# A change to a kernel

A Trainium2 kernel in Tile for eight cores. Each change is traced through the code before it is run; then its result is given, and at the end why.

## The inputs

From the reference program:

~~~python
kernel_name = 'mk_seq_postln_d2_jaxref_r8_e1020f'
~~~

The reference program's inputs, by name, type and shape, before any split over the cores:

~~~text
L0_attn_x: bfloat16 [16, 512, 128]
L0_attn_k1: bfloat16 [16, 128]
L0_attn_k2: bfloat16 [16, 128]
L0_attn_k3: bfloat16 [16, 128]
L0_attn_a1: bfloat16 [16, 64, 1]
L0_attn_a2: bfloat16 [16, 64, 1]
L0_attn_b1: bfloat16 [16, 64, 1]
L0_attn_b2: bfloat16 [16, 64, 1]
L0_attn_c: bfloat16 [16, 64, 1]
L0_attn_value_weight: bfloat16 [16, 128, 64]
L0_attn_output_weight: bfloat16 [16, 128, 64]
L0_ffn_Wr: bfloat16 [128, 8]
L0_ffn_br: bfloat16 [8]
L0_ffn_W1: bfloat16 [8, 128, 256]
L0_ffn_b1: bfloat16 [8, 256]
L0_ffn_W2: bfloat16 [8, 256, 128]
L0_ffn_b2: bfloat16 [8, 128]
L1_attn_Wqkv: bfloat16 [384, 128]
L1_attn_Wout: bfloat16 [128, 128]
L1_attn_Wpos: bfloat16 [16, 4]
L1_attn_coeffs: bfloat16 [4, 101]
L1_ffn_gate_w: bfloat16 [8, 128]
L1_ffn_shared_gate: bfloat16 [256, 128]
L1_ffn_shared_up: bfloat16 [256, 128]
L1_ffn_shared_down: bfloat16 [128, 256]
L1_ffn_r_gate: bfloat16 [8, 256, 128]
L1_ffn_r_up: bfloat16 [8, 256, 128]
L1_ffn_r_down: bfloat16 [8, 128, 256]
~~~

## The kernel

This version passes the check below. Parts that the changes do not touch are left out, as marked.

~~~python
import numpy as np
import concourse.bass as bass
from concourse import mybir
BF = mybir.dt.bfloat16
FH = mybir.dt.float16
F32 = mybir.dt.float32
ACT = mybir.ActivationFunctionType
OP = mybir.AluOpType
AX = mybir.AxisListType
def input_shard_spec():
    c8 = ("core_a", "core_b", "hbm")
    return {
# ... lines 13 to 18 left out
    }
def _pos_matrix():
    proto = np.linspace(0.0, 1.0, 64).astype(np.float32)
    d = np.abs(np.arange(-511, 513))
    d[-1] = 511
    rel = d.astype(np.float32) / np.float32(511)
    idx = np.clip(np.round(rel * np.float32(63)).astype(np.int64), 0, 63)
    m = np.zeros((64, 1024), np.float32)
    for t in range(64):
        k = idx - t
        m[t] = np.where(k >= 0, proto[np.maximum(k, 0)], 0.0)
    return m.astype(np.float16)
def kernel(tc, ins, outs):
    nc = tc.nc
# ... lines 33 to 39 stand in the diff
        tc.tile_pool(name="dr", bufs=1, space=bass.MemoryType.DRAM) as drp,
    ):
        def const(shape, dt, name):
            return cst.tile(shape, dt, name=name, tag=name)
        def work(shape, dt, name, bufs=2):
            return wrk.tile(shape, dt, name=name, tag=name, bufs=bufs)
        def pw(shape, dt, name):
            return ps.tile(shape, dt, name=name, tag="w", bufs=2)
        def pq(shape, dt, name):
            return ps.tile(shape, dt, name=name, tag="qk", bufs=2)
        def py(shape, dt, name):
            return ps.tile(shape, dt, name=name, tag="y", bufs=1)
        def pv(shape, dt, name):
            return ps.tile(shape, dt, name=name, tag="pv", bufs=1)
        class Stream:
            def __init__(self, name, big, y):
                self.n, self.big, self.y = name, big, y
                self.p = pq if big else pw
            def w(self, shape, dt, name, bufs=1):
                return wrk.tile(shape, dt, name=name, tag=name + self.n, bufs=bufs)
        ident = const([128, 128], BF, "ident")
        iotf = wrk.tile([128, 512], F32, name="iotf", tag="th", bufs=2)
        tri = const([128, 512], BF, "tri")
        identh = const([128, 128], FH, "identh")
        ones1 = const([128, 128], BF, "ones1")
        iw = const([128, 4, 8], F32, "iw")
        pcol = const([128, 1], F32, "pcol")
        mhalf = const([128, 4], F32, "mhalf")
        cblk = const([128, 2], FH, "cblk")
        warm = const([128, 1], F32, "warm")
        b1p = const([128, 256], BF, "b1p")
        b2 = const([128, 128], BF, "b2")
        qz = [const([128, 16, 256], BF, f"qz{i}") for i in range(2)]
        va = [const([128, 4, 16, 9], BF, f"va{i}") for i in range(2)]
        def consts():
            G.memset(ident[:], 1.0)
            G.affine_select(out=ident[:], in_=ident[:], pattern=[[-1, 128]], compare_op=OP.is_equal, fill=0.0, base=0, channel_multiplier=1)
            G.iota(iotf[:], [[1, 512]], base=0, channel_multiplier=0, allow_small_or_imprecise_dtypes=True)
            G.memset(tri[:], 1.0)
            G.affine_select(out=tri[:], in_=tri[:], pattern=[[1, 512]], compare_op=OP.is_ge, fill=0.0, base=0, channel_multiplier=-1)
            G.iota(iw[:], [[0, 4], [-1, 8]], base=8, channel_multiplier=0, allow_small_or_imprecise_dtypes=True)
# ... lines 81 to 90 left out
        xb = [const([128, 4, 128], BF, f"x{b}") for b in range(2)]
# ... lines 92 to 102 left out
        def first_loads():
# ... lines 104 to 106 left out
            Q.dma_start(out=vw[:], in_=ins["L0_attn_value_weight"].rearrange("h w a -> w h a"))
            for i in range(3):
                Q.dma_start(out=kraw[16 * i : 16 * i + 16, :], in_=ins[f"L0_attn_k{i + 1}"][:, :])
            Q.dma_start(out=xb[1][:], in_=xin[1].rearrange("(t p) w -> p t w", p=128))
            Q.dma_start(out=owr[:], in_=ins["L0_attn_output_weight"].rearrange("h w a -> w h a"))
        def small_loads():
            G.dma_start(out=cf[:], in_=ins["L1_attn_coeffs"][:, 0:64])
            G.dma_start(out=wpT[:], in_=ins["L1_attn_Wpos"].rearrange("h f -> f h"), allow_slow_non_contiguous=True)
            G.dma_start(out=pm[:], in_=posm[:, :])
            G.dma_start(out=wr[:], in_=ins["L0_ffn_Wr"][:, :])
            G.dma_start(out=br[:], in_=ins["L0_ffn_br"][None, :])
            G.dma_start(out=b1r, in_=ins["L0_ffn_b1"][:, :])
            G.dma_start(out=b2[0:8, :], in_=ins["L0_ffn_b2"][:, :])
        w1 = const([128, 8, 128, 2], BF, "w1")
        w2 = const([128, 8, 2, 128], BF, "w2")
# ... lines 122 to 127 left out
        def load_w():
            Q.dma_start(out=w1[:], in_=ins["L0_ffn_W1"].rearrange("e d (p c) -> d e p c", c=2))
            Q.dma_start(out=w2[:], in_=ins["L0_ffn_W2"].rearrange("e (p c) d -> p e c d", c=2))
            Q.dma_start(out=wqr[:], in_=ins["L1_attn_Wqkv"].rearrange("(k p) d -> p k d", p=128))
            Q.dma_start(out=wor[:], in_=ins["L1_attn_Wout"][:, :])
            Q.dma_start(out=gwr[:], in_=ins["L1_ffn_gate_w"][:, :])
        def load_ffn1():
            Q.dma_start(out=graw[:, 0:8], in_=ins["L1_ffn_r_gate"].rearrange("e (p c) h -> p e c h", c=2))
            Q.dma_start(out=graw[:, 8], in_=ins["L1_ffn_shared_gate"].rearrange("(p c) h -> p c h", c=2))
            Q.dma_start(out=uraw[:, 0:8], in_=ins["L1_ffn_r_up"].rearrange("e (p c) h -> p e c h", c=2))
            Q.dma_start(out=uraw[:, 8], in_=ins["L1_ffn_shared_up"].rearrange("(p c) h -> p c h", c=2))
            Q.dma_start(out=draw[:, 0:8], in_=ins["L1_ffn_r_down"].rearrange("e h (p c) -> h e p c", c=2))
            Q.dma_start(out=draw[:, 8], in_=ins["L1_ffn_shared_down"].rearrange("h (p c) -> h p c", c=2))
        def evac(dst, src, eng):
            if eng is S:
                S.copy(dst, src)
            else:
                eng.tensor_copy(dst, src)
        def transposes(dst, srcs, ncol, eng=V, scale=None):
# ... lines 147 to 153 stand in the diff
                    S.activation(dst[:, i : i + m, :], p[:, 0:m, :], ACT.Copy, scale=scale)
                else:
                    evac(dst[:, i : i + m, :], p[:, 0:m, :], eng)
                yield
        kT = const([128, 48], BF, "kT")
        owT = const([128, 8, 128], BF, "owT")
        def prep_ow():
            v = wrk.tile([128, 64, 16], BF, name="owp", tag="sl", bufs=2)
            G.tensor_copy(v[:], owr[:].rearrange("w h a -> w a h"))
            return transposes(owT, [v[:, 8 * k : 8 * k + 8, :].rearrange("p a h -> p (a h)") for k in range(8)], 128, S)
        eb = const([128, 16, 896], BF, "eb")
        fdr = drp.tile([16, 1024], BF, name="fdr")
        def prep_pos():
            wps = pw([64, 16], F32, "wps")
            T.matmul(wps[:], lhsT=cf[:], rhs=wpT[:], start=True, stop=True)
            wc = const([64, 16], FH, "wc")
            V.tensor_copy(wc[:], wps[:])
            fsb = wrk.tile([16, 1024], BF, name="fsb", tag="hr", bufs=1)
            for i in range(2):
                fps = pw([16, 512], F32, "fps")
                T.matmul(fps[:], lhsT=wc[:], rhs=pm[:, 512 * i : 512 * i + 512], start=True, stop=True)
                S.activation(fsb[:, 512 * i : 512 * i + 512], fps[:], ACT.Exp)
            Q.dma_start(out=fdr[:], in_=fsb[:])
        def load_eb():
            for h in range(16):
                a = fdr[h, 0:1023]
                src = bass.AP(a.tensor, a.offset, [[1, 128], [1, 896]])
                Q.dma_start(out=eb[:, h, :], in_=src)
# ... lines 182 to 193 stand in the diff
        gT = const([128, 18, 128], BF, "gT")
        uT = const([128, 18, 128], BF, "uT")
        dT = const([128, 18, 128], BF, "dT")
        def prep_ffn1():
# ... lines 198 to 215 stand in the diff
                e = eng[t % len(eng)]
                if e is S:
# ... lines 218 to 227 stand in the diff
        vst = [wrk.tile([128, 4, 64, 16], BF, name=f"vs{b}", tag=("xm", "vs1")[b], bufs=1) for b in range(2)]
        vs = [[vst[b][:, t] for t in range(4)] for b in range(2)]
        x0T = [const([128, 512], BF, f"x0T{b}") for b in range(2)]
        x2T = [const([128, 512], FH, f"x2T{b}") for b in range(2)]
# ... lines 232 to 238 stand in the diff
                T.matmul(z[:, t, :], lhsT=xT[:, 128 * t : 128 * t + 128], rhs=kT[:], start=True, stop=True)
            V.tensor_copy(zs[b][:, :, 0:16], z[:, :, 0:16])
            V.tensor_scalar(zs[b][:, :, 16:48], z[:, :, 16:48], 20.0, -20.0, OP.min, OP.max)
            V.tensor_tensor(zc[b][:, 1], zs[b][:, :, 16:32], zs[b][:, :, 32:48], OP.subtract)
            yield
        def l0v(c, b, engines):
            xT = x0T[b]
            for t in range(4):
                p = c.p([128, 16, 64], F32, "vp")
                for h in (0, 8):
                    T.matmul(p[:, h : h + 8, :], lhsT=xT[:, 128 * t : 128 * t + 128], rhs=vw[:, h : h + 8, :], start=True, stop=True)
                evac(vs[b][t], p[:].rearrange("p h a -> p a h"), engines[t])
                yield
        zc = [const([128, 2, 4, 16], F32, f"zc{b}") for b in range(2)]
        cr = [const([128, 2, 4, 16], BF, f"cr{b}") for b in range(2)]
        p2c = const([128, 4, 8, 2], F32, "p2c")
        def l0c(b, gv):
            z = zs[b][:, :, 0:16].rearrange("p t (r h) -> p t r h", h=2)
            for t in range(4):
                V.tensor_tensor(zc[b][:, 0, t].rearrange("p (r h) -> p r h", h=2), z[:, t], gv[:, 0, t], OP.add)
# ... lines 259 to 262 left out
            S.activation(cr[b][:], zc[b][:], ACT.Exp)
        class L0b:
            def __init__(self, b, y):
                self.b = b
                tag, n = (("msk", 1), ("pr", 6))[b]
                if b == 0:
                    cva = wrk.tile([128, 4, 64, 16], BF, name="cv", tag=tag, bufs=n)
                    self.cvs = [cva[:, t] for t in range(4)]
                else:
                    self.cvs = [wrk.tile([128, 64, 16], BF, name=f"cv{t}", tag=tag, bufs=n)[:] for t in range(4)]
                self.yf, self.o, self.p = y, {}, {}
            def den(self):
                c = cr[self.b]
                self.dp = pw([128, 4, 16], F32, "den")
# ... lines 277 to 281 left out
            def recip(self):
# ... lines 283 to 290 left out
                for u in range(4):
                    for j in range(2):
                        T.matmul(rdp[:, 128 * u : 128 * u + 128], lhsT=rdr[:, j, u].rearrange("p a h -> p (a h)"), rhs=ident[:], start=(j == 0), stop=(j == 1))
                self.rden = work([128, 512], F32, "rden")
                S.copy(self.rden[:], rdp[:])
            def cv(self, t):
                V.tensor_tensor(self.cvs[t], vs[self.b][t], cr[self.b][:, 0, t : t + 1, :].to_broadcast([128, 64, 16]), OP.mult)
            def rv(self, t, eng):
                eng.tensor_tensor(vs[self.b][t], vs[self.b][t], cr[self.b][:, 1, t : t + 1, :].to_broadcast([128, 64, 16]), OP.mult)
            def res(self):
                self.y = self.yf([128, 4, 128], F32, "y0")
                for t in range(4):
                    T.matmul(self.y[:, t, :], lhsT=x0T[self.b][:, 128 * t : 128 * t + 128], rhs=ident[:], start=(t == 0), stop=False, skip_group_check=True)
            def cum(self, k):
                self.p[k] = p = pq([128, 2, 512], F32, "cum")
                for j in range(2):
                    kk = 2 * k + j
                    for t in range(4):
                        T.matmul(p[:, j, 128 * t : 512], lhsT=self.cvs[t][:, 8 * kk : 8 * kk + 8, :], rhs=tri[:, 0 : 512 - 128 * t],
                                 start=(t == 0), stop=False, skip_group_check=True)
                    for t in range(4):
                        T.matmul(p[:, j, 128 * t : 128 * t + 128], lhsT=vs[self.b][t][:, 8 * kk : 8 * kk + 8, :], rhs=ident[:],
                                 start=False, stop=(t == 3), skip_group_check=True)
            def omul(self, k):
                self.o[k] = o = work([128, 2, 512], BF, "o0", bufs=3)
                V.tensor_tensor(o[:], self.p[k][:], self.rden[:].unsqueeze(1).to_broadcast([128, 2, 512]), OP.mult)
            def ymm(self, k):
                for j in range(2):
                    for t in range(4):
                        T.matmul(self.y[:, t, :], lhsT=self.o[k][:, j, 128 * t : 128 * t + 128], rhs=owT[:, 2 * k + j, :],
                                 start=False, stop=(2 * k + j == 7), skip_group_check=True)
        def argmax8(c, l, nt):
            mx = c.w([128, 4], F32, "mx")
            V.tensor_reduce(mx[:, 0:nt], l[:, 0:nt, :], AX.X, OP.max)
            eq = c.w([128, 4, 8], F32, "eq")
            V.tensor_tensor(eq[:, 0:nt], l[:, 0:nt], mx[:, 0:nt].unsqueeze(2).to_broadcast([128, nt, 8]), OP.is_equal)
            V.tensor_tensor(eq[:, 0:nt], eq[:, 0:nt], iw[:, 0:nt], OP.mult)
            m2 = c.w([128, 4], FH, "m2")
            V.tensor_reduce(m2[:, 0:nt], eq[:, 0:nt], AX.X, OP.max)
            return mx, m2
        def bcast_T(c, col, nt, name):
            p = c.p([128, 512], F32, name)
# ... lines 333 to 527 stand in the diff
            ev_ = work([128, 8, 256], BF, "ev", bufs=2)
            with tc.collective(replica_groups=[list(range(8))], shared_outs=[ev_[:]], sems=1) as cc:
                (recv,) = cc.sems
                cc.remote_dma_broadcast_einops(ev_[:], fin[:, 0:nt].rearrange("p t w -> p (t w)"), remote_sem=recv, repeat="R p f -> S p R f")
                cc.wait_inc(recv, 16, acquire=[ev_[:]])
            o = out.rearrange("(r b) (t p) w -> b t p r w", b=2, p=128)[b]
            e = ev_[:].rearrange("p r (t w) -> t p r w", t=nt)
            pending.extend((o[t0 + t], e[t]) for t in range(nt))
        def flush(engines):
            for i, (o, e) in enumerate(pending):
                engines[i % len(engines)].dma_start(out=o, in_=e)
            pending.clear()
        def drive(main, side, k, drain=True):
            for _ in main:
                for _ in range(k):
                    next(side, None)
            if drain:
                for _ in side:
                    pass
        def run(g):
            for _ in g:
                pass
        def chain(*gs):
            for g in gs:
                yield from g
        x1 = [const([128, 4, 128], FH, f"x1_{b}") for b in range(2)]
        x2 = [const([128, 4, 128], FH, f"x2_{b}") for b in range(2)]
# ... lines 555 to 574 stand in the diff
            T.transpose(abp[:], sraw[:], ident[0:5, 0:5])
            abf = const([128, 5], F32, "abf")
            V.tensor_scalar(abf[:, 0:4:2], abp[:, 0:4:2], float(1.0 / (511.0 * TWOPI)), None, OP.mult)
            V.tensor_scalar(abf[:, 1:4:2], abp[:, 1:4:2], float(1.0 / TWOPI), None, OP.mult)
            small_loads()
            lx = l0x(B, 0)
            sinv = []
            for f in range(2):
                sarg = wrk.tile([128, 512], F32, name="sarg", tag="pr", bufs=6)
                skk = wrk.tile([128, 512], F32, name="skk", tag="pr", bufs=6)
                sv = wrk.tile([128, 512], FH, name="sinv", tag="o0", bufs=3)
                V.tensor_scalar(sarg[:], iotf[:], abf[:, 2 * f : 2 * f + 1], abf[:, 2 * f + 1 : 2 * f + 2], OP.mult, OP.add)
                V.tensor_scalar(skk[:], sarg[:], MAGIC, None, OP.add)
                V.scalar_tensor_tensor(skk[:], skk[:], MAGIC, sarg[:], OP.subtract, OP.subtract)
                S.activation(sv[:], skk[:], ACT.Sin, scale=float(-TWOPI))
                sinv.append(sv)
                if f == 0:
                    next(lx)
                    V.tensor_copy(cblk[0:64, 0:1], abp[0:64, 4:5])
                    V.tensor_copy(cblk[64:128, 1:2], abp[64:128, 4:5])
            S.activation(warm[:], warm[:], ACT.Exp)
            run(transposes(kT[:].rearrange("p (o k) -> p o k", o=1), [kraw[:]], 48))
            lx1 = l0x(B, 1)
            lv = l0v(A, 0, [S, V, S, V])
            next(lv)
            pps = pw([128, 4, 2, 2], F32, "pps")
            for f in range(2):
                for t in range(4):
                    T.matmul(pps[:, t, f, :], lhsT=sinv[f][:, t * 128 : t * 128 + 128], rhs=cblk[:], start=True, stop=True)
# ... lines 604 to 606 left out
            with tc.collective(replica_groups=[list(range(8))], shared_outs=[gat[:]], sems=1) as cc:
                (recv,) = cc.sems
                cc.remote_dma_broadcast_einops(gat[:], mine[:], remote_sem=recv, repeat="R p f -> S p R f")
# ... lines 610 to 612 left out
            next(lx)
            next(lx1)
# ... lines 615 to 621 left out
            b0, b1 = L0b(0, py), L0b(1, pv)
            b0.den()
            b0.cv(0)
            b0.rv(0, G)
            b0.recip()
            b0.cv(1)
            next(lv1)
            next(lv1)
            b0.rv(1, G)
            b0.cv(2)
            b0.cv(3)
            run(ow)
            b0.rv(2, V)
            b0.rv(3, V)
            next(lv1)
            next(lv1)
            b1.den()
            for t in range(2):
                b1.cv(t)
                b1.rv(t, G)
            b0.res()
            b0.cum(0)
# ... lines 644 to 647 left out
            b0.cum(1)
            b0.omul(0)
            b0.ymm(0)
            b1.cv(2)
            b1.rv(2, G)
            b0.cum(2)
            b0.omul(1)
            b1.cv(3)
            b1.rv(3, G)
            b0.ymm(1)
            b1.recip()
            b0.cum(3)
            b0.omul(2)
            b0.ymm(2)
            b1.res()
# ... lines 663 to 669 stand in the diff
                    G.memset(qz[i][:, h : h + 8], 0.0)
        def l0_rest():
            for k in range(1, 4):
# ... lines 673 to 712 stand in the diff
~~~

## The check

Each version is built for the chip and then run in the instruction-level simulator with its race detector on. The run must end, and the outputs must be finite and agree with the reference within bounds. A version can fail by a data race, a semaphore race, a deadlock, NaN or inf, wrong values, a read of memory that it has not written, or a refusal by the build. The simulator fills memory that was never written with NaN and refuses most reads of bytes that still belong to an earlier tile. Tile gives a tile its slot at its first write; tiles of one tag take their slots in the order in which the code first writes them, while other ready work may be reordered; a deadlock over slots is found when the kernel is built.

## Change 1, to the kernel above

~~~diff
--- before.py
+++ after.py
@@ -33,7 +33,7 @@
     out = outs[0]
     V, S, G, T, Q = nc.vector, nc.scalar, nc.gpsimd, nc.tensor, nc.sync
     with (
-        tc.manual_schedule(engines={mybir.EngineType.SP}),
+        tc.manual_schedule(),
         tc.sbuf_pool(name="cst", bufs=1) as cst,
         tc.sbuf_pool(name="wrk", bufs=2) as wrk,
         tc.psum_pool(name="ps", bufs=2) as ps,
@@ -147,7 +147,7 @@
             n = len(srcs)
             for i in range(0, n, 4):
                 m = min(4, n - i)
-                p = pw([128, 4, ncol], BF, "tps")
+                p = pq([128, 4, ncol], BF, "tps")
                 for j in range(m):
                     T.transpose(p[:, j, :], srcs[i + j], ident[0:ncol, 0:ncol])
                 if scale is not None:
@@ -182,12 +182,12 @@
         wT = const([128, 4, 128], BF, "wT")
         gwT = const([128, 8], BF, "gwT")
         def prep_attn1():
-            p = pw([128, 4, 128], BF, "tps")
+            p = pq([128, 4, 128], BF, "tps")
             for j in range(3):
                 T.transpose(p[:, j, :], wqr[:, j, :], ident[:])
             T.transpose(p[:, 3, :], wor[:], ident[:])
             S.copy(wT[:], p[:])
-            p2 = pw([128, 8], BF, "gwp")
+            p2 = pq([128, 8], BF, "gwp")
             T.transpose(p2[:], gwr[:], ident[0:8, 0:8])
             S.copy(gwT[:], p2[:])
             yield
@@ -198,18 +198,28 @@
             yield from transposes(gT, [graw[:, i // 2, i % 2, :] for i in range(18)], 128, S)
             yield from transposes(uT, [uraw[:, i // 2, i % 2, :] for i in range(18)], 128, S)
             yield from transposes(dT, [draw[:, i // 2, :, i % 2] for i in range(18)], 128, scale=0.5)
-        def layernorm(c, s, o, nt, eng):
+        def layernorm(c, s, o, nt, eng, mp=None, run_=False):
             st = c.w([128, 4, 6], F32, "st")
             mv = c.w([128, 4, 2], F32, "mv")
             rs = c.w([128, 4], F32, "rs")
             nm = c.w([128, 4], F32, "nm")
+            ve = c.w([128, 4], F32, "ve")
             for t in range(nt):
                 V.bn_stats(st[:, t, :], s[:, t, :])
+                if t % 2:
+                    yield
             for t in range(nt):
                 V.bn_aggr(mv[:, t, :], st[:, t, :])
-            ve = c.w([128, 4], F32, "ve")
-            V.tensor_scalar(ve[:, 0:nt], mv[:, 0:nt, 1], 1e-5, None, OP.add)
+            if mp is None:
+                V.tensor_scalar(ve[:, 0:nt], mv[:, 0:nt, 1], 1e-5, None, OP.add)
+            else:
+                V.tensor_tensor(ve[:, 0:nt], mv[:, 0:nt, 1], mp[1][:, 0:nt], OP.mult)
+                V.tensor_scalar(ve[:, 0:nt], ve[:, 0:nt], 1e-5, None, OP.add)
             G.tensor_tensor(rs[:, 0:nt], ve[:, 0:nt], mhalf[:, 0:nt], OP.pow)
+            yield
+            yield
+            if mp is not None:
+                V.tensor_tensor(rs[:, 0:nt], rs[:, 0:nt], mp[0][:, 0:nt], OP.mult)
             if S in eng:
                 V.scalar_tensor_tensor(nm[:, 0:nt], mv[:, 0:nt, 0], -1.0, rs[:, 0:nt], OP.mult, OP.mult)
             for t in range(nt):
@@ -218,10 +228,13 @@
                     S.activation(o[:, t, :], s[:, t, :], ACT.Identity, scale=rs[:, t : t + 1], bias=nm[:, t : t + 1])
                 else:
                     e.tensor_scalar(o[:, t, :], s[:, t, :], mv[:, t, 0:1], rs[:, t : t + 1], OP.subtract, OP.mult)
+                if t % 2:
+                    yield
         def transpose_x(c, dst, src, idn, dt, nt=4, eng=V):
             p = c.p([128, 4, 128], dt, "xtp")
             for t in range(nt):
                 T.transpose(p[:, t, :], src[:, t, :], idn[:])
+            yield
             evac(dst[:, 0 : 128 * nt].rearrange("p (t n) -> p t n", t=nt), p[:, 0:nt, :], eng)
         def xt_tile(c, name, dt):
             return wrk.tile([128, 512], dt, name=name, tag="xT" + c.n, bufs=2)
@@ -232,7 +245,7 @@
         zs = [const([128, 4, 48], F32, f"zs{b}") for b in range(2)]
         def l0x(c, b):
             xT = x0T[b]
-            transpose_x(c, xT, xb[b], ident, BF, eng=S if b == 0 else V)
+            run(transpose_x(c, xT, xb[b], ident, BF, eng=S if b == 0 else V))
             yield
             z = c.p([128, 4, 48], F32, "z")
             for t in range(4):
@@ -333,195 +346,263 @@
             for t in range(nt):
                 T.matmul(p[:, 128 * t : 128 * t + 128], lhsT=col[:, t : t + 1].to_broadcast([128, 128]), rhs=identh[:], start=True, stop=True)
             return p
-        def ffn0(c, b, x1, x2, ln):
+        GX = (1, 4, 6)
+        GH = (2, 6)
+        def ffn0(c, b, x1, x2, ln, e1):
             xT = xt_tile(c, "x1T", FH)
-            transpose_x(c, xT, x1, identh, FH)
+            yield from transpose_x(c, xT, x1, identh, FH, eng=e1)
+            yield
             l = c.p([128, 4, 8], F32, "l0")
             for t in range(4):
                 T.matmul(l[:, t, :], lhsT=xT[:, 128 * t : 128 * t + 128], rhs=wr[:], start=True, stop=False)
                 T.matmul(l[:, t, :], lhsT=ones1[0:1, :], rhs=br[:], start=False, stop=True)
+            yield
             mx, m2 = argmax8(c, l, 4)
             d = c.w([128, 4, 8], F32, "ld")
             V.tensor_tensor(d[:], l[:], mx[:].unsqueeze(2).to_broadcast([128, 4, 8]), OP.subtract)
             S.activation(d[:], d[:], ACT.Exp)
             yield
             ip = bcast_T(c, m2, 4, "idp")
+            yield
             idx = work([128, 512], FH, "idx")
-            V.tensor_copy(idx[:], ip[:])
-            yield
+            evac(idx[:], ip[:], e1)
+            dn = c.w([128, 4], F32, "dn")
+            V.tensor_reduce(dn[:], d[:], AX.X, OP.add)
+            mp = c.w([128, 4], F32, "mp")
+            V.reciprocal(mp[:], dn[:])
+            mq = c.w([128, 4], F32, "mq")
+            V.tensor_tensor(mq[:], mp[:], mp[:], OP.mult)
+            yield
+            dg = work([128, 4, 128], FH, "dg", bufs=1)
             m = wrk.tile([128, 8, 512], FH, name="msk", tag="msk", bufs=1)
             xm = wrk.tile([128, 8, 512], FH, name="xm", tag="xm", bufs=1)
-            for e in (6, 7, 0, 1, 2, 3, 4, 5):
-                V.tensor_scalar(m[:, e, :], idx[:], float(8 - e), None, OP.is_equal)
-                (G if e > 5 else V).tensor_tensor(xm[:, e, :], xT[:], m[:, e, :], OP.mult)
-                if e % 4 == 1:
-                    yield
             ohT = work([128, 512], BF, "ohT", bufs=1)
-            V.tensor_scalar(ohT[:], idx[:], pcol[:], None, OP.is_equal)
-            mp = c.w([128, 4], F32, "mp")
-            V.tensor_reduce(mp[:], d[:], AX.X, OP.add)
-            V.reciprocal(mp[:], mp[:])
-            yield
             h = work([128, 2, 512], BF, "h0", bufs=1)
             pc = [c.p([128, 512], F32, "hp") for _ in range(2)]
-            for e in (0, 1, 2, 3, 4, 5, 6, 7):
+            def hp(e):
                 for i in range(2):
                     T.matmul(pc[i][:], lhsT=w1[:, e, :, i], rhs=xm[:, e, :], start=(e == 0), stop=False)
-                if e % 2:
-                    yield
+            for e in GX:
+                V.tensor_scalar(m[:, e, :], idx[:], float(8 - e), None, OP.is_equal)
+                G.tensor_tensor(xm[:, e, :], xT[:], m[:, e, :], OP.mult)
+            order = [e for e in range(8) if e not in GX]
+            late = {2: GX[0:1], 4: GX[1:2]}
+            for n, e in enumerate(order):
+                V.tensor_scalar(m[:, e, :], idx[:], float(8 - e), None, OP.is_equal)
+                V.tensor_tensor(xm[:, e, :], xT[:], m[:, e, :], OP.mult)
+                if n:
+                    hp(order[n - 1])
+                for g in late.get(n, ()):
+                    hp(g)
+                if n < 4:
+                    S.activation(dg[:, n, :], identh[:], ACT.Copy, scale=dn[:, n : n + 1])
+                yield
+            V.tensor_scalar(ohT[:], idx[:], pcol[:], None, OP.is_equal)
+            hp(order[-1])
+            hp(GX[2])
             for i in range(2):
                 T.matmul(pc[i][:], lhsT=b1p[:].rearrange("k (p c) -> k p c", c=2)[:, :, i], rhs=ohT[:], start=False, stop=True)
-                if i == 0 and c.big:
+            yield
+            y = c.y([128, 4, 128], F32, "y1")
+            for t in range(4):
+                T.matmul(y[:, t, :], lhsT=ohT[:, 128 * t : 128 * t + 128], rhs=b2[:], start=(t == 0), stop=False, skip_group_check=True)
+                T.matmul(y[:, t, :], lhsT=dg[:, t, :], rhs=x1[:, t, :], start=False, stop=False, skip_group_check=True)
+            for i in range(2):
+                if i == 0 and e1 is S:
                     S.activation(h[:, i, :], pc[i][:], ACT.Relu)
                 else:
                     V.tensor_scalar(h[:, i, :], pc[i][:], 0.0, None, OP.max)
             yield
-            y = c.y([128, 4, 128], F32, "y1")
-            for t in range(4):
-                T.matmul(y[:, t, :], lhsT=ohT[:, 128 * t : 128 * t + 128], rhs=b2[:], start=(t == 0), stop=False, skip_group_check=True)
-            for e in (0, 1, 2, 6, 3, 4, 5, 7):
-                hm = work([128, 2, 512], BF, "hmg" if e > 5 else "hm", bufs=2)
-                (G if e > 5 else V).tensor_tensor(hm[:], h[:], m[:, e : e + 1, :].to_broadcast([128, 2, 512]), OP.mult)
+            yield from select_out(y, h, m, lambda e, i: w2[:, e, i, :], 4)
+            yield
+            yield from layernorm(c, y, x2, 4, ln, (mp, mq))
+            yield
+        def select_out(y, h, m, w, nt):
+            n = 128 * nt
+            order = [e for e in range(8) if e not in GH] + list(GH)
+            hms = {}
+            def hm_(e):
+                hms[e] = work([128, 2, 512], BF, "hmg" if e in GH else "hm", bufs=2)
+                (G if e in GH else V).tensor_tensor(hms[e][:, :, 0:n], h[:, :, 0:n], m[:, e : e + 1, 0:n].to_broadcast([128, 2, n]), OP.mult)
+            def ym_(e, last):
                 for i in range(2):
-                    for t in range(4):
-                        T.matmul(y[:, t, :], lhsT=hm[:, i, 128 * t : 128 * t + 128], rhs=w2[:, e, i, :],
-                                 start=False, stop=(e == 7 and i == 1), skip_group_check=True)
-                yield
-            s = work([128, 4, 128], F32, "s", bufs=1)
-            for t in range(4):
-                V.scalar_tensor_tensor(s[:, t, :], y[:, t, :], mp[:, t : t + 1], x1[:, t, :], OP.mult, OP.add)
-            layernorm(c, s, x2, 4, ln)
-            yield
+                    for t in range(nt):
+                        T.matmul(y[:, t, :], lhsT=hms[e][:, i, 128 * t : 128 * t + 128], rhs=w(e, i),
+                                 start=False, stop=(last and i == 1), skip_group_check=True)
+            for e in GH:
+                hm_(e)
+            for k, e in enumerate(order):
+                if e not in GH:
+                    hm_(e)
+                if k:
+                    ym_(order[k - 1], False)
+                yield
+            ym_(order[-1], True)
         def qkv(c, b, x2, res, e1):
             xT = x2T[b]
-            transpose_x(c, xT, x2, identh, FH, eng=e1)
+            yield from transpose_x(c, xT, x2, identh, FH, eng=e1)
+            yield
             xR = xt_tile(c, "x2R", FH)
             V.tensor_copy(xR[:].rearrange("p (t n) -> p t n", t=4), xT[:].rearrange("p (t n) -> p t n", t=4)[:, :, ::-1])
             qT = work([128, 512], BF, "qT")
             kT_ = work([128, 512], BF, "kT_")
-            yield
             p = c.p([128, 512], F32, "qp")
             T.matmul(p[:], lhsT=wT[:, 0, :], rhs=xT[:], start=True, stop=True)
+            yield
             evac(qT[:], p[:], V)
             p = c.p([128, 512], F32, "qp")
             T.matmul(p[:], lhsT=wT[:, 1, :], rhs=xR[:], start=True, stop=True)
+            res.extend((qT, kT_, va[b]))
+            yield
             evac(kT_[:], p[:], e1)
-            yield
             p = c.p([128, 4, 128], F32, "vp1")
             for t in range(4):
                 T.matmul(p[:, t, :], lhsT=xR[:, 128 * t : 128 * t + 128], rhs=wT[:, 2, :], start=True, stop=True)
+            yield
             evac(va[b][:, :, :, 0:8], p[:].rearrange("p t (h d) -> p t h d", h=16), e1)
-            res.extend((qT, kT_, va[b]))
             yield
         def load_qz(qh, qT):
             for h in range(16):
                 Q.dma_start(out=qz[qh][8 * h : 8 * h + 8, h, :], in_=qT[8 * h : 8 * h + 8, 256 * qh : 256 * qh + 256])
         SC = float(8.0 ** -0.5)
-        cnt = [0]
         ready = set()
-        def attn(b, r, o1):
-            qT, kT_, va = r
-            for qh in range(2):
-                acc = pv([128, 2, 16, 9], F32, "acc")
-                first = True
-                for gp in range(2):
-                    for k in range(2):
-                        h0 = 8 * gp + 4 * k
-                        for jt in range(4):
-                            s = pq([128, 4, 256], F32, "sc")
-                            for i in (0, 2):
-                                T.matmul(s[:, i : i + 2, :], lhsT=kT_[:, 128 * jt : 128 * jt + 128],
-                                         rhs=qz[qh][:, h0 + i : h0 + i + 2, :], start=True, stop=True)
-                            pr = work([128, 4, 256], BF, "pr", bufs=6)
-                            S.activation(pr[:], s[:], ACT.Exp, scale=SC)
-                            off = 384 - 128 * jt + 256 * qh
-                            ebv = eb[:, h0 : h0 + 4, off : off + 256]
-                            eng = G if cnt[0] % 4 == 3 else V
-                            cnt[0] += 1
-                            prv = pr[:]
-                            eng.tensor_tensor(prv, prv, ebv, OP.mult)
-                            for i in range(4):
-                                for it in range(2):
-                                    T.matmul(acc[:, it, h0 + i, :], lhsT=pr[:, i, 128 * it : 128 * it + 128], rhs=va[:, jt, h0 + i, :],
-                                             start=first, stop=(jt == 3), skip_group_check=True)
-                                    first = False
-                            yield
+        units = [(b, qh, h0, jt) for b in range(2) for qh in range(2) for h0 in (0, 4, 8, 12) for jt in range(4)]
+        sc, pr, acc = {}, {}, {}
+        r = [[], []]
+        def u_scores(n):
+            b, qh, h0, jt = units[n]
+            sc[n] = pq([128, 4, 256], F32, "sc")
+            for i in (0, 2):
+                T.matmul(sc[n][:, i : i + 2, :], lhsT=r[b][1][:, 128 * jt : 128 * jt + 128],
+                         rhs=qz[qh][:, h0 + i : h0 + i + 2, :], start=True, stop=True)
+        def u_exp(n):
+            pr[n] = work([128, 4, 256], BF, "pr", bufs=6)
+            S.activation(pr[n][:], sc.pop(n)[:], ACT.Exp, scale=SC)
+        def on_pool(n):
+            return n % 4 == 2
+        def u_bias(n):
+            b, qh, h0, jt = units[n]
+            off = 384 - 128 * jt + 256 * qh
+            (G if on_pool(n) else V).tensor_tensor(pr[n][:], pr[n][:], eb[:, h0 : h0 + 4, off : off + 256], OP.mult)
+        def u_values(n):
+            b, qh, h0, jt = units[n]
+            if n % 16 == 0:
+                acc[0] = pv([128, 2, 16, 9], F32, "acc")
+            a, p = acc[0], pr.pop(n)
+            for i in range(4):
+                for it in range(2):
+                    T.matmul(a[:, it, h0 + i, :], lhsT=p[:, i, 128 * it : 128 * it + 128], rhs=r[b][2][:, jt, h0 + i, :],
+                             start=(n % 16 == 0 and i == 0 and it == 0), stop=(jt == 3), skip_group_check=True)
+            if n % 16 == 15:
                 rc = work([128, 2, 16], F32, "rc")
-                V.reciprocal(rc[:], acc[:, :, :, 8])
-                V.tensor_tensor(o1[:, 2 * qh : 2 * qh + 2, :].rearrange("p t (h d) -> p t h d", h=16), acc[:, :, :, 0:8],
+                V.reciprocal(rc[:], a[:, :, :, 8])
+                V.tensor_tensor(o1[b][:, 2 * qh : 2 * qh + 2, :].rearrange("p t (h d) -> p t h d", h=16), a[:, :, :, 0:8],
                                 rc[:].unsqueeze(3).to_broadcast([128, 2, 16, 8]), OP.mult)
                 ready.add((b, qh))
-        def proj(c, b, o1, x3, t0, nt, eng):
+        def proj(c, b, o1, x3, t0, nt, eng, e1):
             oT = xt_tile(c, "oT", BF)
-            transpose_x(c, oT, o1[:, t0 : t0 + nt], ident, BF, nt)
+            yield from transpose_x(c, oT, o1[:, t0 : t0 + nt], ident, BF, nt, e1)
+            yield
             p = c.y([128, 4, 128], F32, "yp")
             for t in range(nt):
                 T.matmul(p[:, t, :], lhsT=oT[:, 128 * t : 128 * t + 128], rhs=wT[:, 3, :], start=True, stop=False)
                 T.matmul(p[:, t, :], lhsT=x2T[b][:, 128 * (t0 + t) : 128 * (t0 + t) + 128], rhs=identh[:], start=False, stop=True)
-            layernorm(c, p, x3[:, t0 : t0 + nt], nt, eng)
-            yield
-        def ffn1(c, x3, fin, t0, nt, eng):
+            yield
+            yield from layernorm(c, p, x3[:, t0 : t0 + nt], nt, eng)
+            yield
+        def ffn1_tiles():
+            return (
+                wrk.tile([128, 8, 512], FH, name="msk", tag="msk", bufs=1),
+                wrk.tile([128, 8, 512], FH, name="xm", tag="xm", bufs=1),
+                work([128, 2, 512], BF, "h0", bufs=1),
+                work([128, 2, 512], BF, "hr", bufs=1),
+            )
+        def ffn1(c, x3, fin, t0, nt, eng, e1, tiles):
             n = 128 * nt
             x3v = x3[:, t0 : t0 + nt]
             xT = xt_tile(c, "x3T", FH)
-            transpose_x(c, xT, x3v, identh, FH, nt)
+            yield from transpose_x(c, xT, x3v, identh, FH, nt, e1)
+            yield
             l = c.p([128, 4, 8], F32, "l1")
             for t in range(nt):
                 T.matmul(l[:, t, :], lhsT=xT[:, 128 * t : 128 * t + 128], rhs=gwT[:], start=True, stop=True)
+            yield
             mx, m2 = argmax8(c, l, nt)
             sg = c.w([128, 4], F32, "sg")
             S.activation(sg[:, 0:nt], mx[:, 0:nt], ACT.Tanh, scale=0.5)
             sgh = c.w([128, 4], FH, "sgh")
             V.tensor_scalar(sgh[:, 0:nt], sg[:, 0:nt], 0.5, 0.5, OP.mult, OP.add)
-            yield
-            ip = bcast_T(c, m2, nt, "idp")
-            idx = work([128, 512], FH, "idx")
-            V.tensor_copy(idx[:, 0:n], ip[:, 0:n])
-            sp = bcast_T(c, sgh, nt, "scp")
-            xsT = xt_tile(c, "xsT", FH)
-            V.tensor_tensor(xsT[:, 0:n], xT[:, 0:n], sp[:, 0:n], OP.mult)
-            m = wrk.tile([128, 8, 512], FH, name="msk", tag="msk", bufs=1)
-            xm = wrk.tile([128, 8, 512], FH, name="xm", tag="xm", bufs=1)
-            yield
             y = c.y([128, 4, 128], F32, "y2")
             for t in range(nt):
                 T.matmul(y[:, t, :], lhsT=xT[:, 128 * t : 128 * t + 128], rhs=identh[:], start=(t == 0), stop=False, skip_group_check=True)
-            def swiglu(ci, pairs, h):
-                gp = c.p([128, 512], F32, "gp")
-                up = c.p([128, 512], F32, "up")
-                for i, (e, xx) in enumerate(pairs):
-                    st, sp_ = i == 0, i == len(pairs) - 1
-                    T.matmul(gp[:, 0:n], lhsT=gT[:, 2 * e + ci, :], rhs=xx, start=st, stop=sp_)
-                    T.matmul(up[:, 0:n], lhsT=uT[:, 2 * e + ci, :], rhs=xx, start=st, stop=sp_)
-                th = work([128, 512], F32, "th")
-                S.activation(th[:, 0:n], gp[:, 0:n], ACT.Tanh, scale=0.5)
-                sl = work([128, 512], F32, "sl")
-                V.scalar_tensor_tensor(sl[:, 0:n], th[:, 0:n], 1.0, gp[:, 0:n], OP.add, OP.mult)
-                V.tensor_tensor(h[:, ci, 0:n], sl[:, 0:n], up[:, 0:n], OP.mult)
-            hs = work([128, 2, 512], BF, "h0", bufs=1)
+            yield
+            ip = bcast_T(c, m2, nt, "idp")
+            sp = bcast_T(c, sgh, nt, "scp")
+            yield
+            idx = work([128, 512], FH, "idx")
+            evac(idx[:, 0:n], ip[:, 0:n], e1)
+            xsT = xt_tile(c, "xsT", FH)
+            V.tensor_tensor(xsT[:, 0:n], xT[:, 0:n], sp[:, 0:n], OP.mult)
+            tiles.extend(ffn1_tiles() if not tiles else ())
+            m, xm, hs, hr = (i[:, :, 128 * t0 : 128 * t0 + n] for i in tiles)
+            yield
+            class Glu:
+                def __init__(self, ci, h):
+                    self.ci, self.h = ci, h
+                    self.g = c.p([128, 512], F32, "gp")
+                    self.u = c.p([128, 512], F32, "up")
+                def mm(self, e, xx, first, last):
+                    T.matmul(self.g[:, 0:n], lhsT=gT[:, 2 * e + self.ci, :], rhs=xx, start=first, stop=last)
+                    T.matmul(self.u[:, 0:n], lhsT=uT[:, 2 * e + self.ci, :], rhs=xx, start=first, stop=last)
+                def act(self):
+                    self.th = work([128, 512], F32, "th")
+                    S.activation(self.th[:, 0:n], self.g[:, 0:n], ACT.Tanh, scale=0.5)
+                def mul(self):
+                    sl = work([128, 512], F32, "sl")
+                    V.scalar_tensor_tensor(sl[:, 0:n], self.th[:, 0:n], 1.0, self.g[:, 0:n], OP.add, OP.mult)
+                    V.tensor_tensor(self.h[:, self.ci, 0:n], sl[:, 0:n], self.u[:, 0:n], OP.mult)
+            def mask(e, eng):
+                V.tensor_scalar(m[:, e, 0:n], idx[:, 0:n], float(8 - e), None, OP.is_equal)
+                eng.tensor_tensor(xm[:, e, 0:n], xsT[:, 0:n], m[:, e, 0:n], OP.mult)
+            g = Glu(0, hs)
+            g.mm(8, xT[:, 0:n], True, True)
+            for e in GX:
+                mask(e, G)
+            yield
+            g.act()
+            mask(0, V)
+            yield
+            g.mul()
+            yield
+            g = Glu(1, hs)
+            g.mm(8, xT[:, 0:n], True, True)
+            mask(2, V)
+            yield
+            g.act()
+            mask(3, V)
+            yield
+            g.mul()
+            yield
+            order = [e for e in range(8) if e not in GX] + list(GX)
             for ci in range(2):
-                swiglu(ci, [(8, xT[:, 0:n])], hs)
-                for e in range(4 * ci, 4 * ci + 4):
-                    V.tensor_scalar(m[:, e, 0:n], idx[:, 0:n], float(8 - e), None, OP.is_equal)
-                    (G if e % 4 == 3 else V).tensor_tensor(xm[:, e, 0:n], xsT[:, 0:n], m[:, e, 0:n], OP.mult)
-                yield
-            for ci in range(2):
-                for t in range(nt):
-                    T.matmul(y[:, t, :], lhsT=hs[:, ci, 128 * t : 128 * t + 128], rhs=dT[:, 16 + ci, :],
-                             start=False, stop=False, skip_group_check=True)
-            hr = work([128, 2, 512], BF, "hr", bufs=1)
-            for ci in range(2):
-                swiglu(ci, [(e, xm[:, e, 0:n]) for e in range(8)], hr)
-                yield
-            for e in (0, 1, 2, 6, 3, 4, 5, 7):
-                hm = work([128, 2, 512], BF, "hmg" if e > 5 else "hm", bufs=2)
-                (G if e > 5 and nt == 4 else V).tensor_tensor(hm[:, :, 0:n], hr[:, :, 0:n], m[:, e : e + 1, 0:n].to_broadcast([128, 2, n]), OP.mult)
-                for ci in range(2):
-                    for t in range(nt):
-                        T.matmul(y[:, t, :], lhsT=hm[:, ci, 128 * t : 128 * t + 128], rhs=dT[:, 2 * e + ci, :],
-                                 start=False, stop=(e == 7 and ci == 1), skip_group_check=True)
-                yield
-            layernorm(c, y, fin, nt, eng)
+                g = Glu(ci, hr)
+                for k, e in enumerate(order):
+                    g.mm(e, xm[:, e, 0:n], k == 0, k == 7)
+                    if ci == 0 and k in (0, 1):
+                        mask((5, 7)[k], V)
+                    if ci == 0 and k in (2, 4):
+                        for t in range(nt):
+                            T.matmul(y[:, t, :], lhsT=hs[:, k // 4, 128 * t : 128 * t + 128], rhs=dT[:, 16 + k // 4, :],
+                                     start=False, stop=False, skip_group_check=True)
+                    if k % 2:
+                        yield
+                g.act()
+                yield
+                g.mul()
+                yield
+            yield from select_out(y, hr, m, lambda e, i: dT[:, 2 * e + i, :], nt)
+            yield
+            yield from layernorm(c, y, fin, nt, eng)
             yield
         pending = []
         def send(b, fin, t0, nt):
@@ -555,20 +636,20 @@
         x3 = [const([128, 4, 128], FH, f"x3_{b}") for b in range(2)]
         o1 = [const([128, 4, 128], BF, f"o1_{b}") for b in range(2)]
         fin = [const([128, 4, 128], BF, f"fin{i}") for i in range(4)]
-        A = Stream("a", True, py)
+        A = Stream("a", True, pv)
         B = Stream("b", False, pv)
         C = Stream("b", False, py)
-        def tail(c, b, f, t0, nt, e1, e2):
-            while (b, t0 // 2) not in ready:
-                yield
-            yield from proj(c, b, o1[b], x3[b], t0, nt, e1)
-            yield from ffn1(c, x3[b], fin[f], t0, nt, e2)
-            send(b, fin[f], t0, nt)
+        F = Stream("a", False, py)
+        def tail(c, b, f, t0, nt, eng, e1, tiles):
+            while any((b, (t0 + t) // 2) not in ready for t in range(nt)):
+                yield
+            yield from proj(c, b, o1[b], x3[b], t0, nt, eng, e1)
+            yield from ffn1(c, x3[b], fin[f], t0, nt, eng, e1, tiles)
+            for t in range(0, nt, 2):
+                send(b, fin[f][:, t : t + 2], t0 + t, 2)
         MAGIC = 12582912.0
         TWOPI = 2 * np.pi
-        ET = mybir.EngineType
-        r0, r1 = [], []
-        with tc.manual_schedule(engines={ET.PE, ET.DVE, ET.Activation, ET.Pool, ET.SP}):
+        if True:
             first_loads()
             consts()
             abp = pw([128, 5], BF, "abp")
@@ -663,7 +744,7 @@
             b1.cum(0)
             b0.omul(3)
             b0.ymm(3)
-            layernorm(A, b0.y, x1[0], 4, [V])
+            ln0 = layernorm(F, b0.y, x1[0], 4, [S])
             for i in range(2):
                 G.memset(va[i][:, :, :, 8:9], 1.0)
                 for h in (0, 8):
@@ -673,40 +754,51 @@
                 b1.cum(k)
                 yield
                 b1.omul(k - 1)
+                yield
                 b1.ymm(k - 1)
                 yield
             b1.omul(3)
+            yield
             b1.ymm(3)
             yield
-            layernorm(B, b1.y, x1[1], 4, [S])
-            yield
-        side = chain(l0_rest(), prep_attn1(), prep_ffn1())
-        drive(ffn0(A, 0, x1[0], x2[0], [V]), side, 1, False)
-        drive(qkv(A, 0, x2[0], r0, S), side, 1, False)
-        side = chain(side, ffn0(C, 1, x1[1], x2[1], [V]), qkv(C, 1, x2[1], r1, V), tail(C, 0, 0, 0, 2, [V], [V]))
+            yield from layernorm(B, b1.y, x1[1], 4, [S])
+            yield
+        side = chain(prep_attn1(), l0_rest(), prep_ffn1())
+        drive(chain(ln0, ffn0(F, 0, x1[0], x2[0], [S], S), qkv(F, 0, x2[0], r[0], S)), side, 1, False)
         for qh in range(2):
-            load_qz(qh, r0[0])
-        q1 = False
-        for n, _ in enumerate(attn(0, r0, o1[0])):
+            load_qz(qh, r[0][0])
+        side = chain(side, ffn0(C, 1, x1[1], x2[1], [V], S), qkv(C, 1, x2[1], r[1], V), tail(C, 0, 0, 0, 4, [V], S, []))
+        last = []
+        side2 = tail(C, 1, 1, 0, 2, [V], V, last)
+        u_scores(0)
+        q1 = 0
+        for n in range(len(units) + 3):
+            if n + 1 == 32:
+                while len(r[1]) < 3 or q1 < 1:
+                    next(side)
+                    if r[1] and q1 == 0:
+                        load_qz(0, r[1][0])
+                        q1 = 1
+                next(side)
+                load_qz(1, r[1][0])
+            if n + 1 < len(units):
+                u_scores(n + 1)
+            if n < len(units):
+                u_exp(n)
+                if on_pool(n):
+                    u_bias(n)
+            if 1 <= n <= len(units) and not on_pool(n - 1):
+                u_bias(n - 1)
             next(side, None)
-            if n % 4 == 3:
+            if n % 2:
                 next(side, None)
-            if r1 and not q1 and n >= 16:
-                load_qz(0, r1[0])
-                q1 = True
-        while not r1:
-            next(side)
-        if not q1:
-            load_qz(0, r1[0])
-        load_qz(1, r1[0])
-        side = chain(side, tail(C, 0, 1, 2, 2, [V], [V]), tail(C, 1, 2, 0, 2, [V], [V]))
-        for n, _ in enumerate(attn(1, r1, o1[1])):
-            next(side, None)
-            if n % 2 == 1:
-                next(side, None)
-            if n >= 16:
+            if n >= 16 and r[1] and q1 == 0:
+                load_qz(0, r[1][0])
+                q1 = 1
+            if n >= 3:
+                u_values(n - 3)
+            if n > 48:
                 flush([Q])
         run(side)
-        flush([Q])
-        run(tail(A, 1, 3, 2, 2, [V], [V]))
+        drive(tail(A, 1, 2, 2, 2, [S], S, last), side2, 1)
         flush([Q, S])
~~~

### Trace

1. Hunks in order.
- `tc.manual_schedule()` replaces the SP-only form, so every engine now keeps code order.
- `transposes` and `prep_attn1` move from tag "w" to tag "qk".
- `layernorm` becomes a generator with `mp`.
- `transpose_x` yields.
- `ffn0` is reordered; `dg` replaces `s`.
- `select_out` is new (tags hm, hmg).
- `qkv` publishes `res` earlier.
- Attention becomes a 64-unit pipeline over sc, pr, acc.
- `proj` and `ffn1` are split; msk/xm/h0/hr may be shared.
- A takes `pv`; F is new.
- The tails change, and so do the sends and flushes.

2. Generators. Is any converted call left undriven? `l0x` uses `run(transpose_x(...))`. `ffn0`, `qkv`, `proj` and `ffn1` use `yield from`. `ln0` heads the first `drive` chain, and batch 1's layernorm is `yield from` in `l0_rest`. All bodies execute.

3. PSUM tag "qk" (2 slots) at the prologue's end. `b1.cum(0)` is live until `b1.omul(0)`. `prep_attn1` then takes p and, after `S.copy(wT...)`, p2. At most two are live, since p is read before p2 is written. If p2 had to await cum(0)'s slot, the V work ahead of `omul(0)` is only ln0's, which reads `b0.y`, so no cycle forms. In `l0_rest`, cum(k) and cum(k-1) are live, and F uses "w".

4. Is the side drained before attention? ln0 gives 6 yields, `ffn0` about 30 and `qkv` 6, so about 42 side steps. The side needs about 1+11+7+15=34. So `b1.cvs` leaves tag pr before `u_exp(0)`. The live pr tiles are n..n-3, four of six.

5. `ffn0` arithmetic. `order` is [0,2,3,5,7]. The hp calls run 0 (start), 2, 1, 3, 5, 4, 7, 6: all eight, the first with start. `dg[:, n]` is filled for n=0..3 and read after the loop. Is dropping `s` right? y now holds u = y + dn·x1, and the old s is mp·u with mp=1/dn. The layernorm uses var·mq+1e-5, power -0.5, then times mp: the same value. fp16 rounding of dn is relative 2^-11, small. The "w" tiles xtp, l, ip, pc are read before their slot is needed again.

6. `S.activation(dg..., ACT.Copy, scale=dn[:, n:n+1])`: the ScalarE page says scale may be an immediate or a per-partition pointer. The Trainium skill does not give the details of Copy's operand handling, so a little doubt stays here.

7. `select_out`. `order` is [0,1,3,4,5,7,2,6]. hm: hm_(k) is written while k-1 is live and k-2 was consumed in the previous step, so two slots suffice. hmg holds experts 2 and 6. The last ym carries stop.

8. Attention. At n=0 scores(0) and scores(1) are live, then exp(0). A middle trip n=20: scores(21), exp(20), bias(19) on V, values(17). 18 and 22 have n%4==2 and go to G immediately after exp. The last trip n=66 does values(63), and bias(63) ran at n=64. acc restarts at n%16==0 after the reciprocal and the multiply into o1, both earlier in code. One start per 16 units; other columns find clear bits and overwrite.

9. `res.extend((qT, kT_, va[b]))` stands before kT_ is evacuated. Can scores(32) read kT_ before a writer exists in code? At n=31 the while loop stops at the earliest on the yield just after extend, with qT already evacuated. Then the unconditional `next(side)` runs `evac(kT_[:], p[:], e1)`, before `u_scores(32)`. va is evacuated by the following side steps at n=31, ahead of values(32) at n=35. That `next(side)` cannot exhaust the chain, because the tail waits for (0,1), ready only at n=34.

10. qz overwrite. `load_qz(0, r[1][0])` comes at n>=16, and the last old reader scores(15) was traced at n=14. `load_qz(1,...)` at n=31 follows scores(31), traced at n=30. Both are tracked write-after-read orders.

11. `ffn1`. Masked inputs `xm`: G writes 1,4,6; V writes 0,2,3 in the shared stage; 5 and 7 at k=0 and k=1, read at k=3 and k=4. hs[0] and hs[1] are read at k=2 and k=4, after both `g.mul()`. gp/up of one Glu are read by mul before the next Glu writes. oT is dead when xsT, the third "xT" tile, takes its slot.

12. The final drive: A (pv, qk, t0=2) and C (py, w, t0=0) share `last`, with slices 256:512 and 0:256, disjoint. hm is shared: V writes A0, C0, A1. A1 needs A0's slot, freed by ym(A0), which stands later in code but on PE and depends only on hm A0. The streams are in lockstep, PE order ymA0, ymC0, ymA1, so there is no cycle. hmg: C's expert 2 waits on G for ymA2; the PE queue has ymA2 before ymC2 and none of the earlier ones needs G's blocked work. Then C's 6 follows ymC2 or ymA6. Also no cycle.

13. ev has two slots and `flush([Q])` after `run(side)` is gone. Tail (C,0) has side steps from n=35 to 66: 32+16=48. `proj` needs 10 and `ffn1` 40, so both sends fall in `run(side)`, after the last loop flush. ev1 and ev2 are therefore unread in code when A sends ev3. Does ev3 deadlock? Its first write waits for flush DMAs of ev1 on SP and ACT, coded after both sends. ACT's preceding work is A's layernorm, which precedes its send; C's pow on G and its layernorm begin before A's send too. The flush of ev1 and ev2 depends only on their own receives, so the queues clear if the collective does not put a waiting instruction on SP or ACT ahead of the flush. The printed lines do not show which engine holds it. A possible fault, not a shown one.

14. Sends: `fin[f][:, t:t+2]` with t0+t gives tiles 0-1 and 2-3 of batch 0; A and C send batch 1. All four output parts are covered, and the last flush empties `pending`.

15. Space: tag s (2 KiB) goes, dg (1 KiB) and small columns come. G operands are all SBUF; PSUM evacuations are on S or V.

16. Weighing: no certain fault was found. The riskiest new access is scores(32) on kT_, closed by the `next(side)` before `load_qz(1, r[1][0])`. The remaining risk is a slot deadlock over ev with the late flush, then Copy with a pointer scale. The forecast is a pass.

Verdict before the run: it passes the check (chance of passing: 73 in 100).

### Result

The version passed the check.

## Why change 1 passed

A near version deadlocked:

~~~text
concourse.bass_interp.DeadlockException: Deadlock detected!
Tile gp_2679 (needed by I-2681, InstMatmult from kernel.py::548) is waiting for a slot of tag 'qk' of pool 'ps' (bufs=2); all of that tag's slots are held by gp_2643, up_2644.
Tile msk_2639 (needed by I-2659, InstTensorScalarPtr from kernel.py::558) is waiting for a slot of tag 'msk' (without tag= or offset=, a tile's tag is its name) of pool 'wrk' (bufs=1); all of that tag's slots are held by msk_2633.
If the tiles on a line above must be live at the same time, raise bufs= for their tag or give some of them another tag.
[cut]
~~~

From that version to this one:

~~~diff
--- before.py
+++ after.py
@@ -511,5 +511,12 @@
             yield from layernorm(c, p, x3[:, t0 : t0 + nt], nt, eng)
             yield
-        def ffn1(c, x3, fin, t0, nt, eng, e1):
+        def ffn1_tiles():
+            return (
+                wrk.tile([128, 8, 512], FH, name="msk", tag="msk", bufs=1),
+                wrk.tile([128, 8, 512], FH, name="xm", tag="xm", bufs=1),
+                work([128, 2, 512], BF, "h0", bufs=1),
+                work([128, 2, 512], BF, "hr", bufs=1),
+            )
+        def ffn1(c, x3, fin, t0, nt, eng, e1, tiles):
             n = 128 * nt
             x3v = x3[:, t0 : t0 + nt]
@@ -537,6 +544,6 @@
             xsT = xt_tile(c, "xsT", FH)
             V.tensor_tensor(xsT[:, 0:n], xT[:, 0:n], sp[:, 0:n], OP.mult)
-            m = wrk.tile([128, 8, 512], FH, name="msk", tag="msk", bufs=1)
-            xm = wrk.tile([128, 8, 512], FH, name="xm", tag="xm", bufs=1)
+            tiles.extend(ffn1_tiles() if not tiles else ())
+            m, xm, hs, hr = (i[:, :, 128 * t0 : 128 * t0 + n] for i in tiles)
             yield
             class Glu:
@@ -558,6 +565,4 @@
                 V.tensor_scalar(m[:, e, 0:n], idx[:, 0:n], float(8 - e), None, OP.is_equal)
                 eng.tensor_tensor(xm[:, e, 0:n], xsT[:, 0:n], m[:, e, 0:n], OP.mult)
-            hs = work([128, 2, 512], BF, "h0", bufs=1)
-            hr = work([128, 2, 512], BF, "hr", bufs=1)
             g = Glu(0, hs)
             g.mm(8, xT[:, 0:n], True, True)
@@ -636,9 +641,9 @@
         C = Stream("b", False, py)
         F = Stream("a", False, py)
-        def tail(c, b, f, t0, nt, eng, e1):
+        def tail(c, b, f, t0, nt, eng, e1, tiles):
             while any((b, (t0 + t) // 2) not in ready for t in range(nt)):
                 yield
             yield from proj(c, b, o1[b], x3[b], t0, nt, eng, e1)
-            yield from ffn1(c, x3[b], fin[f], t0, nt, eng, e1)
+            yield from ffn1(c, x3[b], fin[f], t0, nt, eng, e1, tiles)
             for t in range(0, nt, 2):
                 send(b, fin[f][:, t : t + 2], t0 + t, 2)
@@ -763,6 +768,7 @@
         for qh in range(2):
             load_qz(qh, r[0][0])
-        side = chain(side, ffn0(C, 1, x1[1], x2[1], [V], S), qkv(C, 1, x2[1], r[1], V), tail(C, 0, 0, 0, 4, [V], S))
-        side2 = tail(C, 1, 1, 0, 2, [V], V)
+        side = chain(side, ffn0(C, 1, x1[1], x2[1], [V], S), qkv(C, 1, x2[1], r[1], V), tail(C, 0, 0, 0, 4, [V], S, []))
+        last = []
+        side2 = tail(C, 1, 1, 0, 2, [V], V, last)
         u_scores(0)
         q1 = 0
@@ -795,4 +801,4 @@
                 flush([Q])
         run(side)
-        drive(tail(A, 1, 2, 2, 2, [S], S), side2, 1)
+        drive(tail(A, 1, 2, 2, 2, [S], S, last), side2, 1)
         flush([Q, S])
~~~

The riskiest spot is the last `drive`, which alternates two tails, A (`t0=2`) and C (`t0=0`), while tags `msk`, `xm`, `h0` and `hr` have one slot each. Now both calls receive `last`. The first to arrive fills it through `tiles.extend(ffn1_tiles() if not tiles else ())`. The slice `i[:, :, 128 * t0 : 128 * t0 + n]` then gives A columns 256:512 and C columns 0:256 of one tile, so neither waits for the other's slot.

The near version allocated per call. Its message shows `msk_2639` waiting, at an InstTensorScalarPtr, for the slot held by `msk_2633`. The hunk of the second diff that starts at line 558 shows that line: the `V.tensor_scalar` in `mask`. `drive` steps A before C, so `msk_2633` is A's and the waiting write is C's first mask. With code order kept on V, A's later `g.mul()` stands behind it. That `mul` is the last reader of `gp_2643` and `up_2644`. They are in tag `qk`, which of the two tails only A uses. So A's next Glu, `gp_2679`, gets no slot, A never reaches `select_out`, and `msk_2633` is never released.

The deciding rule comes from the message and the code: two interleaved streams must not take turns on a one-slot tag when the second's wait blocks an in-order engine that the first needs before it can release the slot. The near version found this while building, so it produced no program.

On a chip. No chip run of this version is shown, and a pass in the simulator leaves that open.

The trace in hindsight. The forecast was right. Step 12 decided it: it saw that A and C "share `last`, with slices 256:512 and 0:256, disjoint". It tested hm and hmg for a cycle but never asked why one-slot `msk` had to be shared, which is the risk the near version met.

Step 3 is false in "the V work ahead of `omul(0)` is only ln0's": `b0.omul(3)` also follows `b1.cum(0)` and precedes it on V. It reads b0's cum(3), so the close stands.

Step 9 is false in its schedule, and step 16 repeats it. `ffn0` has 29 yields and `qkv` 6, while 46 side steps run before n=31. So `kT_` is evacuated at n=22 and `va` at n=23, the `while` body never runs, and the `next(side)` at n=31 only steps the tail's wait. The access to `kT_` is safe all the same.

The pass settles, for the simulator, step 13's doubt over `ev` with the late flush and step 6's doubt over Copy with a pointer scale. Step 13 left open which engine carries the collective.

To carry over. When two generators that allocate from the same one-slot tag are interleaved under a manual schedule, follow the second one's first write: if it blocks an in-order engine that the first still needs before it can release the slot, the build deadlocks. Sharing one tile by disjoint slices removes that wait.
